# A change to a kernel

A Trainium2 kernel in raw Bass. Each change is traced through the code before it is run; then its result is given, and at the end why.

## The inputs

From the reference program:

~~~python
kernel_name = 'mk_audio_tower_d2_tok_audfeat1024_r4_3ebbc2'
~~~

The reference program's inputs, by name, type and shape:

~~~text
x: float32 [64, 375, 256]
L0_tok_conv_w: float32 [256, 256, 2]
L0_tok_conv_b: float32 [256]
L0_tok_ln_gamma: float32 [256]
L0_tok_ln_beta: float32 [256]
L0_attn_qkv_proj: float32 [768, 256]
L0_attn_qkv_bias: float32 [768]
L0_attn_out_proj: float32 [256, 256]
L0_attn_out_bias: float32 [256]
L0_ffn_w_gate: float32 [704, 256]
L0_ffn_w_up: float32 [704, 256]
L0_ffn_w_down: float32 [256, 704]
L1_attn_omega: float32 [64, 64]
L1_attn_wq: float32 [1024, 256]
L1_attn_wk: float32 [1024, 256]
L1_attn_wv: float32 [1024, 256]
L1_attn_wo: float32 [256, 1024]
L1_attn_bo: float32 [256]
L1_ffn_ln_gamma: float32 [256]
L1_ffn_ln_beta: float32 [256]
L1_ffn_fc1_q: int32 [256, 1024]
L1_ffn_fc1_scales: float32 [2, 1024]
L1_ffn_fc1_bias: float32 [1024]
L1_ffn_fc2_q: int32 [1024, 256]
L1_ffn_fc2_scales: float32 [8, 256]
L1_ffn_fc2_bias: float32 [256]
~~~

## The kernel

This version passes the check below. Parts that the changes do not touch are left out, as marked.

~~~python
import numpy as np
from contextlib import ExitStack
import concourse.bass as bass
from concourse import mybir
fp32 = mybir.dt.float32
fp32r = mybir.dt.float32r
int32 = mybir.dt.int32
ALU = mybir.AluOpType
ACT = mybir.ActivationFunctionType
AX = mybir.AxisListType
BATCH, SEQ, DM = 64, 375, 256
TOK = (SEQ + 1) // 2
EPS = 1e-5
KC = DM // 128
# ... lines 15 to 19 left out
BLOCK = 16
F0C = [(c * 128, min(128, F0 - c * 128)) for c in range((F0 + 127) // 128)]
GROUPS = (F0 + 127) // 128
# ... lines 23 to 38 left out
NT = QT * 128
# ... lines 40 to 47 left out
def wait_for(eng, sem, count, last, per=1):
    if isinstance(count, int):
        count = min(count, last)
        if count <= 0:
            return
    eng.wait_ge(sem, count * per)
class Steps:
    def __init__(self, eng, sem, tile, per):
        self.eng, self.sem, self.base, self.n, self.per = eng, sem, tile * per, 0, per
    def add(self, instruction):
        instruction.then_inc(self.sem, 1)
        self.n += 1
    def wait(self):
        self.eng.wait_ge(self.sem, self.base + self.n)
# ... lines 62 to 64 left out
    def end(self):
        assert self.n == self.per, (self.n, self.per)
# ... lines 67 to 81 stand in the diff
                             small[:rows, k, :nb].unsqueeze(2).broadcast_to([rows, nb, BLOCK]), ALU.mult)
def fp4_round2(dve, st, v, m, out):
    st.add(dve.scalar_tensor_tensor(v, m, MAGIC, v, ALU.max, ALU.subtract))
    st.wait()
    st.add(dve.scalar_tensor_tensor(out, m, MAGIC, v, ALU.max, ALU.subtract))
# ... lines 87 to 104 left out
def layer0(nc, x, conv_w, conv_b, tok_g, tok_b, qkv_w, q_b, k_b, v_b, out_w, out_b, gate_w, up_w, down_w,
           h2_dram, ident, eps, exponent, w1, w1_loaded, wq, wk, wv, wo):
    with ExitStack() as ctx:
        def sb(name, shape, dt=fp32):
            return ctx.enter_context(nc.sbuf_tensor(name, shape, dt))
        def sem(name):
            return ctx.enter_context(nc.semaphore(name))
        conv_sb = sb("conv_sb", [128, 2 * KC, DM])
# ... lines 113 to 124 stand in the diff
        ln1 = sb("ln1", [128, DM])
        ln1T = sb("ln1T", [128, KC, 128])
# ... lines 127 to 137 left out
        ln2 = sb("ln2", [128, DM])
        xq = sb("xq", [128, DM])
        xqT = sb("xqT_hi", [128, KC, 128], fp32r), sb("xqT_lo", [128, KC, 128], fp32r)
# ... lines 141 to 147 stand in the diff
        binade_x, small_x = sb("binade_x", [128, DM]), sb("small_x", [128, 3, DM // BLOCK])
        stats, moments, rstd = sb("stats", [128, 3, 6]), sb("moments", [128, 3, 2]), sb("rstd", [128, 3, 1])
        nbias = sb("nbias", [128, 3, 1])
        psum = [ctx.enter_context(nc.psum_tensor(f"bank{i}", [128, 512], fp32)) for i in range(2)]
        tp, cv = psum
        sc = ctx.enter_context(nc.psum_tensor("sc", [128, 2, 512], fp32))
        pt = ctx.enter_context(nc.psum_tensor("pt", [128, 2, 512], fp32))
# ... lines 155 to 160 stand in the diff
        wraw = {"gate": sb("graw", [128, GROUPS, DM]), "up": sb("uraw", [128, GROUPS, DM]), "down": sb("draw", [128, KC, F0])}
        wflat = {n: t[:].rearrange("p j k -> p (j k)") for n, t in wraw.items()}
        width = {"gate": GROUPS * DM, "up": GROUPS * DM, "down": KC * F0}
        wsmall_t = {n: sb(f"{n}_small", [128, 3, width[n] // BLOCK]) for n in wraw}
# ... lines 165 to 176 stand in the diff
        def exists(t, lag):
            return not isinstance(t, int) or 0 <= t - lag < TILES
        def wait(eng, name, count, per=1):
            wait_for(eng, S[name], count, TILES, per)
        def wait_step(eng, name, tile, per, k):
            if isinstance(tile, int) and not 0 <= tile < TILES:
# ... lines 183 to 185 left out
        def bank_free(eng, t, prior, others):
            for name, tile, per, k in prior + (others if isinstance(t, int) else []):
                wait_step(eng, name, tile, per, k)
# ... lines 189 to 202 left out
        with nc.Block() as block:
# ... lines 204 to 210 stand in the diff
                    wait(sp, "h2_ready", w + 1)
                    for j in range(2):
                        dst = h2_dram[:, bass.ds(2 * w + j, 1), :].rearrange("b a d -> b (a d)")
                        sp.dma_start(dst, h2[par][64 * j:64 * j + 64, :]).then_inc(S[f"h2_stored{par}"], 16)
# ... lines 215 to 219 left out
                def weights(t):
                    if t == 0:
                        sp.dma_start(conv_sb[:], conv_w.rearrange("(c p) n -> p c n", p=128)).then_inc(wconv, 16)
                        load(0, 0)
                        for n, src in (("gate", gate_w), ("up", up_w)):
                            rows = 128 * (GROUPS - 1)
                            sp.dma_start(wraw[n][:, 0:GROUPS - 1, :], src[0:rows, :].rearrange("(j p) k -> p j k", p=128))\
                                .then_inc(W[n]["loaded"], 16)
                            sp.dma_start(wraw[n][0:LAST, GROUPS - 1, :], src[rows:F0, :]).then_inc(W[n]["loaded"], 16)
                            if n == "gate":
                                for dst, v in ((convb_bc, conv_b), (tokg_bc, tok_g), (tokb_bc, tok_b)):
                                    sp.dma_start(dst[:], row_bc(v, 128)).then_inc(wsmall, 16)
                                for dst, v in ((qb_col, q_b), (kb_col, k_b), (vb_col, v_b)):
                                    sp.dma_start(dst[:], v).then_inc(wsmall, 16)
                                for dst, v in ((q_sb, qkv_w[0]), (k_sb, qkv_w[1]), (v_sb, qkv_w[2])):
                                    sp.dma_start(dst[:], v.rearrange("(c p) n -> p c n", p=128)).then_inc(wqkv, 16)
                                sp.dma_start(outw_sb[:], out_w.rearrange("(c p) n -> p c n", p=128)).then_inc(wout, 16)
                                sp.dma_start(outb_bc[:], row_bc(out_b, 128)).then_inc(wout, 16)
                        sp.dma_start(wraw["down"][:], down_w.rearrange("(c p) k -> p c k", p=128)).then_inc(W["down"]["loaded"], 16)
                    if t == 5:
                        for dst, v in (("wq_sb", wq), ("wk_sb", wk), ("wv_sb", wv), ("wo_sb", wo)):
                            sp.dma_start(w1[dst][:], v.rearrange("(c p) n -> p c n", p=128)).then_inc(w1_loaded, 16)
                slots(sp, slot, weights)
                for par in range(2):
                    wait_stored(sp, "h2_stored", TILES - 2 + (TILES + par) % 2, par)
            @block.tensor
            def _(pe):
# ... lines 247 to 251 left out
                def v_product(t):
# ... lines 253 to 259 left out
                                                 start=c == 0, stop=c == KC - 1)
# ... lines 261 to 270 stand in the diff
                              [("attT_copied", t - 3, 1, 1), ("xqT_split", t - 4, 1, 1)])
                    wait(pe, "xq_ready", t - 2)
                    transposes(tp, [(128 * c, xq[:, 128 * c:128 * (c + 1)]) for c in range(KC)], "xq_transposed")
                def scores(t):
                    if isinstance(t, int) and t == 1:
                        pe.wait_ge(wfold, 6 + 2 * KC)
                    wait(pe, "qk_copied", t, QK)
                    wait(pe, "att_step", t - 1, ATT)
                    pe.sem_inc(S["scores_seen"], 1)
# ... lines 280 to 291 left out
                def gate(t, r):
                    if isinstance(t, int) and t == 3 and r == 0:
                        pe.wait_ge(wlow, 8)
# ... lines 295 to 306 left out
                def att_transpose(t):
                    bank_free(pe, t, [("xqT_split", t - 3, 1, 1)],
                              [("ln1T_copied", t - 1, 1, 1), ("attT_copied", t - 3, 1, 1)])
                    wait(pe, "att_step", t - 1, ATT)
                    av = att[:].rearrange("p h d -> p (h d)")
# ... lines 312 to 319 stand in the diff
                    last.then_inc(S["hq_transposed"], 1)
                def outproj(t):
                    bank_free(pe, t, [("y_step", t, YS, 1)], [("h2_ready", t - 5, 1, 1), ("h1_step", t - 3, H1S, 1)])
                    wait(pe, "attT_copied", t - 1)
                    for c in range(KC):
                        last = pe.matmul(cv[:, 0:DM], attT[:, c, :], outw_sb[:, c, :], start=c == 0, stop=c == KC - 1)
# ... lines 326 to 335 stand in the diff
                              [("xqT_split", t - 3, 1, 1), ("ln1T_copied", t - 1, 1, 1)])
                    wait(pe, "ln1_ready", t + 1)
                    transposes(tp, [(128 * c, ln1[:, 128 * c:128 * (c + 1)]) for c in range(KC)], "ln1_transposed")
# ... lines 339 to 345 stand in the diff
                                            P[:, 2 * i:2 * i + 2, :], ident[:])
                    last.then_inc(S["p_transposed"], 1)
                def qk_product(t):
                    if isinstance(t, int) and t == 0:
                        value_bias()
                        pe.wait_ge(wqkv, 16 * 3)
                    bank_free(pe, t, [("hh_step", t - 3, HH, 3)], [("qk_copied", t - 1, QK, QK)])
# ... lines 353 to 359 left out
                def pv_product(t, par):
                    wait(pe, "PT_copied", t)
# ... lines 362 to 409 left out
                def weight_rows(n, c, h):
                    for j in range(3 * h, 3 * h + 3):
                        rows = 128 if j < GROUPS - 1 else LAST
                        o = 128 * (j - 3 * h)
                        last = pe.transpose(pt[:, h, o:o + rows], wraw[n][0:rows, j, 128 * c:128 * (c + 1)],
                                            ident[0:rows, 0:rows])
                    last.then_inc(wtrans, 1)
# ... lines 417 to 423 stand in the diff
                    for c in range(KC):
                        last = pe.matmul(sc[:, 0, 0:DM], vb_wide[:, c, :], outw_sb[:, c, :], start=c == 0, stop=c == KC - 1)
                    last.then_inc(vbias, 1)
                def weight_jobs(n):
                    i = ("gate", "up").index(n)
                    pe.wait_ge(W[n]["ready"], 1)
                    pe.wait_ge(S["PT_copied"], 1)
                    for k in range(2 * KC):
                        if 4 * i + k >= 2:
                            pe.wait_ge(wlow, 4 * i + k - 1)
                        weight_rows(n, k // 2, k % 2)
                def down_jobs():
                    pe.wait_ge(W["down"]["ready"], 1)
                    pe.wait_ge(S["PT_copied"], 3)
# ... lines 438 to 444 stand in the diff
                        last.then_inc(wtrans, 1)
                slots(pe, slot, weights)
            @block.scalar
            def _(act):
                def copy(dst, src, done):
                    act.activation(dst, src, ACT.Copy).then_inc(S[done], 1)
# ... lines 451 to 464 left out
                def h1_copy(t, par):
                    wait_step(act, "h1_step", t - 3, H1S, 1)
                    wait(act, "h2_ready", t - 4)
                    copy(h1b[par][:], h1[par][:], "h1b_ready")
# ... lines 469 to 484 left out
                def att_copy(t):
                    wait(act, "att_transposed", t - 1)
                    wait(act, "outproj_done", t - 2)
                    copy(attT[:], tp[:, 0:256], "attT_copied")
                def exponentials(t):
                    wait(act, "shift_step", t, SHIFT)
                    act.activation(P[:], P[:], ACT.Exp, scale=SCALE0).then_inc(S["probs_ready"], 1)
# ... lines 492 to 499 stand in the diff
                    copy(ln1T[:], tp[:, 0:256], "ln1T_copied")
                    if isinstance(t, int) and t == 0:
                        weight_magnitude("gate")
                def probs_copy(t):
                    wait(act, "p_transposed", t)
                    wait(act, "pv_done", t - 1)
                    copy(PT[:].rearrange("p i t -> p (i t)"), pt[:].rearrange("p a b -> p (a b)"), "PT_copied")
# ... lines 507 to 509 left out
                def hq_magnitude(t):
                    wait(act, "hv_ready", t - 2)
                    wait(act, "hqb_step", t - 3, ROUND2_OPS)
                    magnitude(binade[:], hh[:], "habs_ready")
# ... lines 514 to 519 left out
                def ln0_normalize(t):
                    wait(act, "rs0", t + 1, 4)
                    wait(act, "gb_step", t, 3)
                    wait(act, "ln1_ready", t)
                    normalize(h0[:], y0[:], 0, "ln0")
                def ln1_normalize(t):
                    wait(act, "rs1", t + 1, 4)
                    wait(act, "ln1_transposed", t)
                    normalize(ln1[:], h0[:], 1, "ln1_ready")
                def ln2_normalize(t, par):
# ... lines 530 to 540 stand in the diff
                        down_copy()
                    if exists(t, 3):
# ... lines 543 to 553 left out
                    if isinstance(t, int) and t == 2:
                        weight_high("up")
                    if exists(t, 0):
# ... lines 557 to 572 stand in the diff
                    if isinstance(t, int) and t == 0:
                        weight_magnitude("up")
                    if isinstance(t, int) and t == 2:
                        weight_magnitude("down")
                def weight_magnitude(n):
                    act.wait_ge(W[n]["scaled"], 1)
# ... lines 579 to 584 stand in the diff
                    return slice(384 * h, min(F0, 384 * (h + 1)))
                def weight_high(n):
                    i = ("gate", "up").index(n)
                    for k in range(2 * KC):
# ... lines 589 to 591 left out
                        copy_weight((gate_w0, up_w0)[i][0][:, c, w], pt[:, h, 0:w.stop - w.start])
                def down_copy():
                    for c in range(KC):
                        k = slice(128 * c, 128 * (c + 1))
                        for h in range(2):
# ... lines 597 to 604 stand in the diff
            @block.vector
            def _(dve):
                def row_statistics(st, k, src):
                    st.wait()
                    st.add(dve.bn_stats(stats[:, k, :], src))
                def row_moments(st, k):
                    st.wait_alone(S["stats_seen"])
                    st.add(dve.bn_aggr(moments[:, k, :], stats[:, k, :]))
                    st.end()
                def hq_round(z):
                    wait(dve, "habs_ready", z + 1)
                    wait(dve, "hq_transposed", z)
# ... lines 617 to 619 left out
                def conv_read(t):
                    wait(dve, "conv_done", t + 1)
                    wait(dve, "ln0", t)
                    st = Steps(dve, S["y_step"], t, YS)
# ... lines 624 to 649 left out
                def hq_scales(z):
                    wait(dve, "hq_ready", z)
# ... lines 652 to 655 left out
                def h1_add(y, par):
                    wait(dve, "outproj_done", y + 1)
                    wait(dve, "gb_step", y + 1, 3)
                    wait(dve, "h1b_ready", y - 1)
                    st = Steps(dve, S["h1_step"], y, H1S)
                    st.add(dve.tensor_tensor(h1[par][:], cv[:, 0:DM], h0b[par][:], ALU.add))
                    return st
                def h2_add(w, par):
                    wait(dve, "down_done", w + 1)
# ... lines 665 to 676 stand in the diff
                def xq_round(y, st):
                    wait(dve, "xabs_ready", y + 1)
                    wait(dve, "xq_transposed", y)
                    fp4_round2(dve, st, ln2[:], binade_x[:], xq[:])
                    st.end()
                def att_divide(y):
# ... lines 683 to 686 left out
                    st.add(dve.reciprocal(rden[:], o[:, :, D0]))
                    st.wait()
                    st.add(dve.tensor_tensor(att[:], o[:, :, 0:D0], rden[:].unsqueeze(2).broadcast_to([128, H0, D0]),
                                             ALU.mult))
                    st.end()
                def xq_low(t):
# ... lines 693 to 698 stand in the diff
                    n_st.add(dve.bn_stats(stats[:, 1, :], h0[:]))
                    return n_st
                def slot(t, par):
# ... lines 702 to 706 left out
                    if exists(t, 0):
# ... lines 708 to 723 stand in the diff
                        dve.wait_ge(vbias, 1)
                        dve.tensor_tensor(outb_bc[:], outb_bc[:], sc[:, 0, 0:DM], ALU.add).then_inc(wfold, 1)
                        weight_scales("up", 2)
                        weight_round("gate")
                    if isinstance(t, int) and t == 1:
                        dve.wait_ge(S["rs1"], 4 * 2)
# ... lines 730 to 734 left out
                    if isinstance(t, int) and t == 2:
                        weight_low("up")
                    if exists(t, 3):
                        glu_gate(t - 3, 1)
# ... lines 739 to 748 stand in the diff
                        att_divide(t - 1)
                    if isinstance(t, int) and t == 2:
# ... lines 751 to 764 left out
                def weights(t):
                    if t == 0:
                        for n in ("gate", "up"):
                            dve.memset(wraw[n][LAST:128, GROUPS - 1, :], 0.0).then_inc(wpad, 1)
# ... lines 769 to 776 left out
                        for kk in range(2):
# ... lines 778 to 783 stand in the diff
                        dve.tensor_tensor(rowmask[:], eighths[:, 0:4], eighths[:, 4:8], ALU.add).then_inc(wfold, 1)
                        dve.wait_ge(wfold, 5 + KC)
                        for c in range(KC):
                            dve.tensor_scalar(kb_masked[:, c, :], rowmask[:], kb_col[:, c:c + 1], None, ALU.mult)\
                                .then_inc(wfold, 1)
                        weight_scales("gate", 2)
                def weight_low(n):
                    i = ("gate", "up").index(n)
                    for k in range(2 * KC):
# ... lines 793 to 795 left out
                        hi, lo = (x[:, c, w] for x in (gate_w0, up_w0)[i])
# ... lines 797 to 802 stand in the diff
                def rsqrt(t, k):
                    name = f"rs{k}"
                    pool.tensor_tensor(rstd[:, k, :], moments[:, k, 1:2], eps[:, 0:1], ALU.add).then_inc(S[name], 1)
                    pool.tensor_scalar(nbias[:, k, :], moments[:, k, 0:1], -1.0, None, ALU.mult).then_inc(S[name], 1)
                    pool.wait_ge(S[name], 4 * t + 1)
# ... lines 808 to 813 stand in the diff
                        wait_step(pool, "h1_step", t - 3, H1S, 1)
                        pool.tensor_tensor(h0b[1 - par][:], h0[:], outb_bc[:], ALU.add).then_inc(S["gb_step"], 1)
                    if exists(t, 4):
                        wait(pool, "hqb_step", t - 3, ROUND2_OPS)
                        fp4_scaled(pool, hq[:], hq[:], small, 1, 128, F0).then_inc(S["hq_ready"], 1)
# ... lines 819 to 824 stand in the diff
                        pool.tensor_tensor(h0[:], h0[:], tokb_bc[:], ALU.add).then_inc(S["gb_step"], 1)
                        wait(pool, "st1", t + 1, ST1)
                        rsqrt(t, 1)
                    if isinstance(t, int) and t == 0:
# ... lines 829 to 836 left out
                    if exists(t, 3):
                        wait(pool, "hqa_step", t - 2, SCALE_OPS)
                        fp4_scaled(pool, hh[:], hh[:], small, 2, 128, F0).then_inc(S["hv_ready"], 1)
                    if exists(t, 2):
                        wait(pool, "xq_step", t - 1, XQ)
                        fp4_scaled(pool, xq[:], xq[:], small_x, 1, 128, DM).then_inc(S["xq_ready"], 1)
                def weight_scaled(n):
                    pool.wait_ge(W[n]["scales"], SCALE_OPS)
                    fp4_scaled(pool, wflat[n], wflat[n], wsmall_t[n], 2, 128, width[n]).then_inc(W[n]["scaled"], 1)
                def weight_values(n):
                    pool.wait_ge(W[n]["round"], ROUND2_OPS)
                    fp4_scaled(pool, wflat[n], wflat[n], wsmall_t[n], 1, 128, width[n]).then_inc(W[n]["ready"], 1)
                def weights(t):
                    if t == 0:
# ... lines 851 to 860 left out
                                           pattern=[[-D0, 8]], channel_multiplier=1).then_inc(wconst, 1)
# ... lines 862 to 867 stand in the diff
                        pool.wait_ge(wfold, 6 + 2 * KC)
# ... lines 869 to 871 left out
def product3(pe, out, lhs, rhs, start, stop):
    pe.matmul(out, lhs[0], rhs[1], start=start, stop=False)
    pe.matmul(out, lhs[1], rhs[0], start=False, stop=False)
    return pe.matmul(out, lhs[0], rhs[0], start=False, stop=stop)
def layer1(nc, omega, bo, ln_g, ln_b, fc1_q, fc1_s, fc1_b, fc2_q, fc2_s, fc2_b, h2_dram, out, ident, eps, exponent,
           w1, w1_memory, w1_loaded):
    GCH = SLOTS * CH
    with ExitStack() as ctx:
        def sb(name, shape, dt=fp32):
            return ctx.enter_context(nc.sbuf_tensor(name, shape, dt))
        def split(name, shape):
            return sb(name + "_hi", shape, fp32r), sb(name + "_lo", shape, fp32r)
        def sem(name):
            return ctx.enter_context(nc.semaphore(name))
# ... lines 886 to 896 left out
        cload, cconst, cstep, csplit = sem("cload"), sem("cconst"), sem("cstep"), sem("csplit")
        czero = sem("czero")
        q1_loaded, q2_loaded, s2_loaded = sem("q1_loaded"), sem("q2_loaded"), sem("s2_loaded")
        with ExitStack() as tmp:
# ... lines 901 to 905 left out
            with nc.Block() as block:
                @block.sync
                def _(sp):
                    sp.dma_start(q1[:], fc1_q.rearrange("(c p) n -> p c n", p=GROUP)).then_inc(q1_loaded, 16)
                    sp.dma_start(q2[:], fc2_q.rearrange("(c p) n -> p c n", p=GROUP)).then_inc(q2_loaded, 16)
                    sp.dma_start(w2[:].rearrange("p c n -> p (c n)"),
                                 row_bc(fc2_s.rearrange("c n -> (c n)"), 128)).then_inc(s2_loaded, 16)
                    for dst, src in ((bo_bc, bo), (lng_bc, ln_g), (lnb_bc, ln_b), (fc2b_bc, fc2_b)):
                        sp.dma_start(dst[:], row_bc(src, 128)).then_inc(cload, 16)
                    sp.dma_start(fc1b[:], fc1_b).then_inc(cload, 16)
                    sp.dma_start(fc1s[:], fc1_s).then_inc(cload, 16)
                    sp.wait_ge(cconst, 1)
                    for h in range(2):
                        p = slice(64 * h, 64 * h + 64)
                        sp.dma_start(omega2[p, p], omega).then_inc(cload, 16)
# ... lines 921 to 944 left out
                def _(act):
                    def high(dst, src):
                        act.activation(dst, src, ACT.Copy).then_inc(csplit, 1)
# ... lines 948 to 957 left out
                def _(dve):
                    def low(dst, src, hi, n):
                        dve.wait_ge(csplit, n)
                        dve.tensor_tensor(dst[:], src, hi[:].bitcast(fp32), ALU.subtract).then_inc(cstep, 1)
# ... lines 962 to 970 left out
                    dve.tensor_scalar(fc1_w[:], q1[:], -128.0, None, ALU.add).then_inc(cstep, 1)
# ... lines 972 to 975 left out
                    dve.scalar_tensor_tensor(w2[:], q2[:], -128.0, w2[:], ALU.add, ALU.mult).then_inc(cstep, 1)
# ... lines 977 to 987 left out
        xT, hT = split("xT1", [128, KC, NT]), split("hT", [128, KC, NT])
# ... lines 989 to 1002 left out
        S = {n: sem(n) for n in (
# ... lines 1004 to 1013 left out
        def wait(eng, name, slot_count, per=1):
            wait_for(eng, S[name], slot_count, SLOTS, per)
# ... lines 1016 to 1040 left out
        def run_place(table, s, c, n, par, lag=0):
# ... lines 1042 to 1049 left out
        with nc.Block() as block:
            @block.sync
            def _(sp):
                def step(s, c, par):
                    if c == 1 and has_slot(s + 1):
                        wait(sp, "xn_ready", s + 1, QT)
                        wait(sp, "h3_start", s + 1)
# ... lines 1057 to 1062 left out
                    if c == 2 and has_slot(s - 3):
                        wait(sp, "out_ready", s - 2, 8)
# ... lines 1065 to 1071 left out
                for par in range(2):
                    sp.wait_ge(S[f"out_stored{par}"], 48 * ((SLOTS + 1 - par) // 2))
            @block.tensor
            def _(pe):
                read = [[], []]
                def bank_free(i):
                    for name, count in read[i]:
                        pe.wait_ge(S[name], count)
                    read[i].clear()
                def c1_qk(s, c, g):
                    if c == 0:
                        wait(pe, "xT_lo", s + 1, KC)
# ... lines 1084 to 1099 left out
                def c3_scores(g, b):
# ... lines 1101 to 1103 left out
                    pe.sem_inc(S["scores_seen"], 1)
# ... lines 1105 to 1224 left out
            def _(act):
                def copy(dst, src, done):
                    act.activation(dst, src, ACT.Copy).then_inc(S[done], 1)
# ... lines 1228 to 1298 left out
            def _(dve):
                def low(dst, src, hi, done):
                    dve.tensor_tensor(dst, src, hi.bitcast(fp32), ALU.subtract).then_inc(S[done], 1)
# ... lines 1302 to 1330 left out
                def xn_transpose(s):
                    for k in range(KC):
                        dve.wait_ge(S["xT_hi"], s * 2 + (k + 1))
# ... lines 1334 to 1338 left out
                def add_rows(s, j, dst, ready, added):
                    if j > 0:
                        dve.wait_ge(S[added], s * 8 + 2 * j)
                    for i, q in enumerate((slice(0, 2), slice(2, 3))):
                        dve.wait_ge(S[ready], s * 8 + (2 * j + (i + 1)))
                        d = dst[:, q, :].rearrange("p q d -> p (q d)")
                        dve.tensor_tensor(d, A_flat[:, DM * q.start:DM * q.stop], d, ALU.add).then_inc(S[added], 1)
# ... lines 1346 to 1353 left out
                def fc1(s, f):
                    dve.wait_ge(S["fc1_done"], s * (2 * FC) + (2 * f + 2))
                    dve.wait_ge(S[f"pre_step{f % 2}"], s * 8 + (2 * (f // 2) + 1))
                    dve.scalar_tensor_tensor(pre[f % 2][:], A[:, 1, 0:NT], fc1s[:, FC + f:FC + f + 1], pre[f % 2][:],
                                             ALU.mult, ALU.add).then_inc(S[f"pre_step{f % 2}"], 1)
                def fc1_y(s, f):
                    dve.wait_ge(S["tanh_done"], s * FC + (f + 1))
                    y = tanh_y[f % 2][:]
                    dve.scalar_tensor_tensor(y, y, 1.0, pre[f % 2][:], ALU.add, ALU.mult).then_inc(S["y_ready"], 1)
                def statistics(s, k, src, name):
# ... lines 1364 to 1366 left out
                    st.wait_alone(S["stats_seen"])
# ... lines 1368 to 1370 left out
                def normalize(s, k, dst, src, name):
                    for q in range(QT):
                        dve.tensor_scalar(dst[:, q, :], src[:, q, :], moments[:, k, q, 0:1], rstd[:, k, q:q + 1],
                                          ALU.subtract, ALU.mult).then_inc(S[name], 1)
# ... lines 1375 to 1506 left out
~~~

## The check

Each version is built for the chip and then run in the instruction-level simulator with its race detector on. The run must end, and the outputs must be finite and agree with the reference within bounds. A version can fail by a data race, a semaphore race, a deadlock, NaN or inf, wrong values, a read of memory that it has not written, or a refusal by the build. The simulator fills memory that was never written with NaN and refuses most reads of bytes that still belong to an earlier tile.

## Change 1, to the kernel above

~~~diff
--- before.py
+++ after.py
@@ -67,15 +67,19 @@
 def blocks(ap):
     return ap.rearrange("p (b k) -> p b k", k=BLOCK)
 SCALE_OPS, ROUND2_OPS = 4, 2
-def fp4_scales(dve, st, x, small, rows, width, gain=1.0):
+def fp4_amax(dve, st, x, small, rows, width):
+    st.add(dve.tensor_reduce(small[:rows, 0, :width // BLOCK], blocks(x), AX.X, ALU.max, apply_absolute_value=True))
+def fp4_inverse(dve, st, small, rows, width, gain=1.0):
     amax, scale, inv = (small[:rows, k, :width // BLOCK] for k in range(3))
-    st.add(dve.tensor_reduce(amax, blocks(x), AX.X, ALU.max, apply_absolute_value=True))
     st.wait()
     st.add(dve.tensor_scalar(scale, amax, 1.0 / (6.0 * gain), 1e-12, ALU.mult, ALU.max))
     st.wait()
     st.add(dve.tensor_scalar(inv, scale, gain * NUDGE, None, ALU.mult))
     st.wait()
     st.add(dve.reciprocal(inv, inv))
+def fp4_scales(dve, st, x, small, rows, width, gain=1.0):
+    fp4_amax(dve, st, x, small, rows, width)
+    fp4_inverse(dve, st, small, rows, width, gain)
 def fp4_scaled(eng, out, x, small, k, rows, width):
     nb = width // BLOCK
     return eng.tensor_tensor(blocks(out), blocks(x),
@@ -113,12 +117,14 @@
         q_sb, k_sb, v_sb = (sb(n, [128, KC, DM]) for n in ("q_sb", "k_sb", "v_sb"))
         outw_sb = sb("outw_sb", [128, KC, DM])
         gate_w0, up_w0 = (tuple(sb(f"{n}_{p}", [128, KC, F0], fp32r) for p in ("hi", "lo")) for n in ("gate", "up"))
-        down_sb = sb("down_sb", [128, len(F0C), DM])
+        down_w0 = tuple(sb(f"down_{p}", [128, len(F0C), DM], fp32r) for p in ("hi", "lo"))
         convb_bc, tokg_bc, tokb_bc, outb_bc = (sb(n, [128, DM]) for n in ("convb_bc", "tokg_bc", "tokb_bc", "outb_bc"))
         qb_col, kb_col, vb_col = (sb(n, [128, KC]) for n in ("qb_col", "kb_col", "vb_col"))
         vb_wide = sb("vb_wide", [128, KC, 128])
         eighths, rowmask, kb_masked = sb("eighths", [128, 8]), sb("rowmask", [128, 4]), sb("kb_masked", [128, KC, 4])
+        conv_w0 = tuple(sb(f"conv_{p}", [128, 2 * KC, DM], fp32r) for p in ("hi", "lo"))
         xT = [sb(f"xT{i}", [128, 2 * KC, 128]) for i in range(2)]
+        xTs = sb("xT_hi", [128, 2 * KC, 128], fp32r), sb("xT_lo", [128, 2 * KC, 128], fp32r)
         y0 = sb("y0", [128, DM])
         h0 = sb("h0", [128, DM])
         h0b = [sb(f"h0b{i}", [128, DM]) for i in range(2)]
@@ -141,7 +147,7 @@
         tanh_g = sb("tanh_g", [128, GW])
         hh = sb("hh", [128, F0])
         hq = sb("hq", [128, F0])
-        hqT = sb("hqT", [128, len(F0C), 128])
+        hqT = tuple(sb(f"hqT_{p}", [128, len(F0C), 128], fp32r) for p in ("hi", "lo"))
         h2 = [sb(f"h2_{i}", [128, DM]) for i in range(2)]
         binade = sb("binade", [128, F0])
         small = sb("small", [128, 3, 128])
@@ -155,6 +161,7 @@
         gu = ctx.enter_context(nc.psum_tensor("gu", [128, 2, 512], fp32))
         wconv, wsmall, wqkv, wout = sem("wconv"), sem("wsmall"), sem("wqkv"), sem("wout")
         wconst, vones, wfold, vbias = sem("wconst"), sem("vones"), sem("wfold"), sem("vbias")
+        wconv_hi, wconv_lo = sem("wconv_hi"), sem("wconv_lo")
         wpad, wtrans, whigh, wlow, wdown = sem("wpad"), sem("wtrans"), sem("whigh"), sem("wlow"), sem("wdown")
         W = {n: {k: sem(f"{n}_{k}") for k in ("loaded", "scales", "scaled", "abs", "round", "ready")}
              for n in ("gate", "up", "down")}
@@ -165,12 +172,12 @@
         wmag = {n: sb(f"{n}_mag", [128, width[n]]) for n in wraw}
         LAST = F0 - 128 * (GROUPS - 1)
         S = {n: sem(n) for n in (
-            "stats_seen", "scores_seen", "rs0", "rs1", "rs2", "x_loaded0", "x_loaded1", "conv_done", "y_step", "ln0", "gb_step", "st1",
+            "stats_seen", "scores_seen", "rs0", "rs1", "rs2", "x_loaded0", "x_loaded1", "x_high", "x_low", "conv_done", "y_step", "ln0", "gb_step", "st1",
             "ln1_ready", "ln1_transposed", "ln1T_copied", "qk_done", "v_done", "qk_copied", "vblk_ready",
             "scores_done", "shift_step", "probs_ready", "p_transposed", "PT_copied", "pv_done", "att_step",
             "att_transposed", "attT_copied", "outproj_done", "h1_step", "h1b_ready", "ln2_ready", "xq_step", "xabs_ready", "xq_ready",
             "xq_transposed", "xqT_copied", "xqT_split", "gate_done", "up_done", "tanh_done", "hh_step", "hqa_step", "hv_ready", "habs_ready", "hqb_step",
-            "hq_ready", "hq_transposed", "hqT_copied", "down_done", "h2_ready", "h2_stored0", "h2_stored1")}
+            "hq_ready", "hq_transposed", "hqT_copied", "hqT_split", "down_done", "h2_ready", "h2_stored0", "h2_stored1")}
         QK, YS, H1S, ST1, HH, SHIFT, ATT = KC + 4 * KC, 3, 3, 2, 4, 2, 2
         XM = SCALE_OPS + 1
         XQ = XM + ROUND2_OPS
@@ -204,7 +211,7 @@
             @block.sync
             def _(sp):
                 def load(t, par):
-                    wait(sp, "conv_done", t - 1)
+                    wait(sp, "x_low", t - 1)
                     sp.dma_start(xT[par][:].rearrange("p c t -> p (c t)"), x[bass.ds(t * 128, 128), :])\
                         .then_inc(S[f"x_loaded{par}"], 16)
                 def store(w, par):
@@ -261,10 +268,10 @@
                     last.then_inc(S["v_done"], 1)
                 def conv(t, par):
                     bank_free(pe, t, [("h2_ready", t - 5, 1, 1)], [("h1_step", t - 3, H1S, 1), ("y_step", t - 1, YS, 1)])
-                    pe.wait_ge(S[f"x_loaded{par}"], t * 8 + (16 - 8 * par))
+                    wait(pe, "x_low", t + 1)
                     for c in range(2 * KC):
-                        last = pe.matmul(cv[:, 0:DM], xT[par][:, c, :], conv_sb[:, c, :], start=c == 0,
-                                         stop=c == 2 * KC - 1)
+                        last = product3(pe, cv[:, 0:DM], [x[:, c, :] for x in xTs], [w[:, c, :] for w in conv_w0],
+                                        c == 0, c == 2 * KC - 1)
                     last.then_inc(S["conv_done"], 1)
                 def xq_transpose(t):
                     bank_free(pe, t, [("ln1T_copied", t - 1, 1, 1)],
@@ -312,8 +319,8 @@
                     transposes(tp, [(128 * c, av[:, 128 * c:128 * (c + 1)]) for c in range(KC)], "att_transposed")
                 def hq_transpose(t):
                     if isinstance(t, int) and t == 4:
-                        pe.wait_ge(wdown, 6)
-                    bank_free(pe, t, [("PT_copied", t - 2, 1, 1)], [("hqT_copied", t - 5, 2, 2)])
+                        pe.wait_ge(wlow, 8 + 6)
+                    bank_free(pe, t, [("PT_copied", t - 2, 1, 1)], [("hqT_split", t - 5, 2, 2)])
                     wait(pe, "hq_ready", t - 3)
                     for f, (o, w) in enumerate(F0C):
                         last = pe.transpose(pt[0:w, f // 4, 128 * (f % 4):128 * (f % 4 + 1)], hq[:, o:o + w], ident[:])
@@ -326,10 +333,10 @@
                     last.then_inc(S["outproj_done"], 1)
                 def down(t):
                     bank_free(pe, t, [("h1_step", t - 2, H1S, 1)], [("y_step", t, YS, 1), ("h2_ready", t - 5, 1, 1)])
-                    wait(pe, "hqT_copied", t - 3, 2)
+                    wait(pe, "hqT_split", t - 3, 2)
                     for f, (o, w) in enumerate(F0C):
-                        last = pe.matmul(cv[:, 0:DM], hqT[0:w, f, :], down_sb[0:w, f, :], start=f == 0,
-                                         stop=f == len(F0C) - 1)
+                        last = product3(pe, cv[:, 0:DM], [x[0:w, f, :] for x in hqT], [x[0:w, f, :] for x in down_w0],
+                                        f == 0, f == len(F0C) - 1)
                     last.then_inc(S["down_done"], 1)
                 def ln1_transpose(t):
                     bank_free(pe, t, [("attT_copied", t - 2, 1, 1)],
@@ -339,7 +346,7 @@
                 def p_transpose(t):
                     if isinstance(t, int) and t == 2:
                         pe.wait_ge(wlow, 8)
-                    bank_free(pe, t, [("hqT_copied", t - 4, 2, 2)], [("PT_copied", t - 2, 1, 1)])
+                    bank_free(pe, t, [("hqT_split", t - 4, 2, 2)], [("PT_copied", t - 2, 1, 1)])
                     wait(pe, "probs_ready", t)
                     for i in range(PAIRS):
                         last = pe.transpose(pt[:, i // 4, 128 * (i % 4):128 * (i % 4 + 1)],
@@ -417,7 +424,7 @@
                 def weights(t):
                     if t == 0:
                         pe.wait_ge(vones, 8)
-                        pe.wait_ge(wfold, 4)
+                        pe.wait_ge(wconv_lo, 1)
                 def value_bias():
                     pe.wait_ge(wfold, 4 + KC)
                     pe.wait_ge(wout, 32)
@@ -438,7 +445,7 @@
                     for k in range(2 * KC):
                         c, h = k // 2, k % 2
                         if k >= 2:
-                            pe.wait_ge(wdown, 2 * c - 1 if h == 0 else 3 * c)
+                            pe.wait_ge(wlow, 8 + (2 * c - 1 if h == 0 else 3 * c))
                         for f, (b, w) in list(enumerate(F0C))[3 * h:3 * h + 3]:
                             last = pe.transpose(pt[0:w, h, 128 * (f - 3 * h):128 * (f - 3 * h + 1)],
                                                 wraw["down"][:, c, b:b + w], ident[:])
@@ -492,8 +499,9 @@
                 def hq_copy(t):
                     wait(act, "hq_transposed", t - 3)
                     wait(act, "down_done", t - 4)
-                    copy(hqT[:, 0:5, :], pt[:].rearrange("p a b -> p (a b)")[:, 0:640], "hqT_copied")
-                    copy(hqT[0:64, 5, :], pt[0:64, 1, 128:256], "hqT_copied")
+                    copy(hqT[0][:, 0:5, :], pt[:].rearrange("p a b -> p (a b)")[:, 0:640].rearrange("p (f t) -> p f t", t=128),
+                         "hqT_copied")
+                    copy(hqT[0][0:64, 5, :], pt[0:64, 1, 128:256], "hqT_copied")
                 def ln1_copy(t):
                     wait(act, "ln1_transposed", t + 1)
                     wait(act, "v_done", t)
@@ -530,11 +538,19 @@
                     wait(act, "rs2", t - 1, 4)
                     wait(act, "xq_step", t - 2, XQ)
                     normalize(ln2[:], h1[par][:], 2, "ln2_ready")
+                def x_copy(t, par):
+                    act.wait_ge(S[f"x_loaded{par}"], t * 8 + (16 - 8 * par))
+                    wait(act, "conv_done", t)
+                    copy(xTs[0][:], xT[par][:], "x_high")
                 def slot(t, par):
                     if exists(t, 3):
                         xq_copy(t)
                     if exists(t, 1):
                         v_copy(t, 1 - par)
+                    if exists(t, 3):
+                        h1_copy(t, 1 - par)
+                    if exists(t, -1):
+                        x_copy(t + 1, 1 - par)
                     if isinstance(t, int) and t == 2:
                         weight_high("gate")
                     if isinstance(t, int) and t == 4:
@@ -557,16 +573,14 @@
                         ln1_normalize(t)
                     if exists(t, 2):
                         ln2_normalize(t, par)
-                    if exists(t, 3):
-                        h1_copy(t, 1 - par)
                     if exists(t, 0):
                         ln1_copy(t)
                     if exists(t, 1):
                         probs_copy(t)
+                    if exists(t, 3):
+                        hq_magnitude(t)
                     if exists(t, 2):
                         xq_magnitude(t)
-                    if exists(t, 3):
-                        hq_magnitude(t)
                     if exists(t, 0):
                         k_copy(t)
                         q_copy(t)
@@ -579,6 +593,9 @@
                     act.activation(wmag[n][:], wflat[n], ACT.Abs, scale=SLOPE).then_inc(W[n]["abs"], 1)
                 def weights(t):
                     if t == 0:
+                        x_copy(0, 0)
+                        act.wait_ge(wfold, 4)
+                        act.activation(conv_w0[0][:], conv_sb[:], ACT.Copy).then_inc(wconv_hi, 1)
                         act.wait_ge(wsmall, 16 * 6)
                         act.wait_ge(wfold, 5 + 2 * KC)
                 def split(h):
@@ -597,8 +614,8 @@
                             act.wait_ge(wtrans, 8 + 2 * c + h + 1)
                             o = pt[:, h, 0:384].rearrange("p (f k) -> p f k", k=128)
                             n = 3 - h
-                            act.activation(down_sb[:, 3 * h:3 * h + n, k], o[:, 0:n, :], ACT.Copy).then_inc(wdown, 1)
-                        act.activation(down_sb[0:LAST, 5, k], o[0:LAST, 2, :], ACT.Copy).then_inc(wdown, 1)
+                            act.activation(down_w0[0][:, 3 * h:3 * h + n, k], o[:, 0:n, :], ACT.Copy).then_inc(wdown, 1)
+                        act.activation(down_w0[0][0:LAST, 5, k], o[0:LAST, 2, :], ACT.Copy).then_inc(wdown, 1)
                 def copy_weight(dst, src):
                     act.activation(dst, src, ACT.Copy).then_inc(whigh, 1)
                 slots(act, slot, weights)
@@ -665,12 +682,14 @@
                     wait(dve, "h1b_ready", w + 1)
                     wait_stored(dve, "h2_stored", w - 2, par)
                     dve.tensor_tensor(h2[par][:], cv[:, 0:DM], h1b[par][:], ALU.add).then_inc(S["h2_ready"], 1)
-                def xq_scales(y):
+                def xq_amax(y):
                     wait(dve, "xq_ready", y)
                     wait(dve, "ln2_ready", y + 1)
                     st = Steps(dve, S["xq_step"], y, XQ)
-                    fp4_scales(dve, st, ln2[:], small_x, 128, DM)
+                    fp4_amax(dve, st, ln2[:], small_x, 128, DM)
                     return st
+                def xq_scales(st):
+                    fp4_inverse(dve, st, small_x, 128, DM)
                 def xq_scaled(st):
                     st.wait()
                     st.add(fp4_scaled(dve, ln2[:], ln2[:], small_x, 2, 128, DM))
@@ -693,6 +712,13 @@
                     wait(dve, "xqT_copied", t - 2)
                     dve.tensor_tensor(xqT[1][:], tp[:, 0:256].rearrange("p (c t) -> p c t", c=KC), xqT[0][:].bitcast(fp32),
                                       ALU.subtract).then_inc(S["xqT_split"], 1)
+                def hq_low(t):
+                    wait(dve, "hqT_copied", t - 3, 2)
+                    dve.tensor_tensor(hqT[1][:, 0:5, :],
+                                      pt[:].rearrange("p a b -> p (a b)")[:, 0:640].rearrange("p (f t) -> p f t", t=128),
+                                      hqT[0][:, 0:5, :].bitcast(fp32), ALU.subtract).then_inc(S["hqT_split"], 1)
+                    dve.tensor_tensor(hqT[1][0:64, 5, :], pt[0:64, 1, 128:256], hqT[0][0:64, 5, :].bitcast(fp32),
+                                      ALU.subtract).then_inc(S["hqT_split"], 1)
                 def ln0_statistics(t):
                     n_st = Steps(dve, S["st1"], t, ST1)
                     wait_step(dve, "gb_step", t, 3, 2)
@@ -708,16 +734,21 @@
                         row_moments(y_st, 0)
                     if isinstance(t, int) and t == 2:
                         weight_low("gate")
+                    if isinstance(t, int) and t == 4:
+                        down_low()
                     if exists(t, 1):
                         s_st = score_max(t - 1)
                         score_shift(t - 1, s_st)
                     if exists(t, 3):
                         glu_gate(t - 3, 0)
                         glu_up(t - 3, 0)
+                    if exists(t, 4):
+                        hq_low(t)
+                    if exists(t, 0):
+                        n_st = ln0_statistics(t)
                     if exists(t, 2):
                         h_st = h1_add(t - 2, par)
                     if exists(t, 0):
-                        n_st = ln0_statistics(t)
                         row_moments(n_st, 1)
                     if isinstance(t, int) and t == 0:
                         dve.wait_ge(wout, 32)
@@ -739,10 +770,12 @@
                         glu_up(t - 3, 1)
                         hq_scales(t - 3)
                     if exists(t, 2):
-                        x_st = xq_scales(t - 2)
-                        xq_scaled(x_st)
+                        x_st = xq_amax(t - 2)
                     if exists(t, 4):
                         h2_add(t - 4, par)
+                    if exists(t, 2):
+                        xq_scales(x_st)
+                        xq_scaled(x_st)
                     if exists(t, 2):
                         xq_round(t - 2, x_st)
                     if exists(t, 1):
@@ -778,6 +811,10 @@
                             for c in range(KC):
                                 w = conv_sb[:, kk * KC + c, c * 128:(c + 1) * 128]
                                 dve.scalar_tensor_tensor(w, ident[:], 0.5, w, ALU.mult, ALU.add).then_inc(wfold, 1)
+                        dve.wait_ge(wfold, 4)
+                        dve.wait_ge(wconv_hi, 1)
+                        dve.tensor_tensor(conv_w0[1][:], conv_sb[:], conv_w0[0][:].bitcast(fp32), ALU.subtract)\
+                            .then_inc(wconv_lo, 1)
                         dve.wait_ge(wsmall, 16 * 6)
                         for c in range(KC):
                             dve.tensor_copy(vb_wide[:, c, :], vb_col[:, c:c + 1].broadcast_to([128, 128])).then_inc(wfold, 1)
@@ -797,6 +834,14 @@
                         dve.tensor_tensor(lo, pt[:, h, 0:w.stop - w.start], hi.bitcast(fp32), ALU.subtract).then_inc(wlow, 1)
                 def split(h):
                     return slice(384 * h, min(F0, 384 * (h + 1)))
+                def down_low():
+                    for c in range(KC):
+                        k = slice(128 * c, 128 * (c + 1))
+                        for h, p, g, count in ((0, 128, slice(0, 3), 1), (1, 128, slice(3, 5), 3), (1, LAST, slice(5, 6), 3)):
+                            dve.wait_ge(wdown, 3 * c + count)
+                            hi, lo = (x[0:p, g, k] for x in down_w0)
+                            o = pt[0:p, h, 0:384].rearrange("p (f k) -> p f k", k=128)[:, g.start - 3 * h:g.stop - 3 * h, :]
+                            dve.tensor_tensor(lo, o, hi.bitcast(fp32), ALU.subtract).then_inc(wlow, 1)
                 slots(dve, slot, weights)
             @block.gpsimd
             def _(pool):
@@ -808,6 +853,10 @@
                     pool.tensor_tensor(rstd[:, k, :], rstd[:, k, :], exponent[:, 0:1], ALU.pow).then_inc(S[name], 1)
                     pool.wait_ge(S[name], 4 * t + 3)
                     pool.tensor_tensor(nbias[:, k, :], nbias[:, k, :], rstd[:, k, :], ALU.mult).then_inc(S[name], 1)
+                def x_low(t, par):
+                    wait(pool, "x_high", t + 1)
+                    pool.tensor_tensor(xTs[1][:], xT[par][:], xTs[0][:].bitcast(fp32), ALU.subtract)\
+                        .then_inc(S["x_low"], 1)
                 def slot(t, par):
                     if exists(t, 1):
                         pool.wait_ge(S["gb_step"], 3 * (t - 1) + 2)
@@ -819,6 +868,9 @@
                     if exists(t, 0):
                         wait(pool, "y_step", t + 1, YS)
                         rsqrt(t, 0)
+                    if exists(t, -1):
+                        x_low(t + 1, 1 - par)
+                    if exists(t, 0):
                         wait(pool, "ln0", t + 1)
                         pool.tensor_tensor(h0[:], h0[:], tokg_bc[:], ALU.mult).then_inc(S["gb_step"], 1)
                         pool.wait_ge(S["gb_step"], 3 * t + 1)
@@ -862,6 +914,7 @@
                         pool.wait_ge(wconst, 8)
                         pool.affine_select(out=eighths[:], in_=eighths[:], compare_op=ALU.is_ge, fill=0.0,
                                            base=D0 - 1, pattern=[[D0, 8]], channel_multiplier=-1).then_inc(wconst, 1)
+                        x_low(0, 0)
                         pool.wait_ge(wsmall, 16 * 6)
                     if t == 1:
                         weight_values("gate")
~~~

### Trace

1. Hunks in order.
- `fp4_scales` splits into `fp4_amax` and `fp4_inverse`.
- New SBUF: `down_w0`, `conv_w0`, `xTs`, and `hqT` as hi/lo pairs, all fp32r. New semaphores: `wconv_hi`, `wconv_lo`, `x_high`, `x_low`, `hqT_split`.
- SP: `load` waits `x_low` instead of `conv_done`.
- PE: `conv` and `down` use `product3`; `conv`, `hq_transpose`, `p_transpose`, `down`, `weights` and `down_jobs` wait on other names (`x_low`, `hqT_split`, `wconv_lo`, `wlow`).
- ACT: `hq_copy` goes to `hqT[0]`; new `x_copy`; `h1_copy` moves earlier; `hq_magnitude` goes before `xq_magnitude`; `weights` makes the conv high part; `down_copy` writes `down_w0[0]`.
- DVE: `xq_amax`/`xq_scales` stand around `h2_add`; new `hq_low` and `down_low`; `ln0_statistics` before `h1_add`; conv low part.
- Pool: new `x_low`, in the slot and in `weights`.

2. Does the split lose the wait between the reduce and the scale? The removed line is only `st.add(dve.tensor_reduce(...))`; the following `st.wait()` stays and is now the first statement of `fp4_inverse`. Between `xq_amax` and `xq_scales` stands `h2_add`, which touches `h2`, `cv` and `h1b`, not `small_x` or `xq_step`. Counts stay 4 scale steps, 1 scaled, 2 round: XQ = 7. Intact.

3. x path, tile 0. SP `load(0, 0)` gives `x_loaded0` = 16. ACT `x_copy(0,0)` waits `0*8+16` = 16; `wait(act,"conv_done",0)` returns at once. `x_high` = 1. Pool `x_low(0,0)` waits 1, writes `xTs[1]`, `x_low` = 1. PE `conv(0)` waits `t + 1` = 1. Tile 1 (par 1): 8+8 = 16 on `x_loaded1`. Tile 2: 16+16 = 32 on `x_loaded0`. Each matches its DMA count.

4. May `xTs` be overwritten while read? `x_copy(t)` waits `conv_done` ≥ t, so conv(t-1) is complete, and conv(t-1) itself waited for x_low(t-1), the other reader of `xTs[0]`. x_low(t) writes `xTs[1]` only after x_high(t), hence after conv(t-1). For the DMA buffer, `load(t)` waits `x_low` ≥ t-1, meaning tile t-2 on the same parity was read by Pool, and by ACT through `x_high`. The load wait is also later than ACT's wait on `x_loaded`, so the two increments are ordered.

5. Conv weights: `wfold` reaches 4 after 2·KC folds. ACT waits `wfold` 4, writes `conv_w0[0]`, gives `wconv_hi`; DVE waits it, writes `conv_w0[1]`, gives `wconv_lo`; PE waits `wconv_lo`. No later `wfold` increment can pass first, since DVE itself blocks on `wconv_hi`. ACT's wait on `x_loaded0` needs only SP. There is no ring here.

6. Does `product3` accumulate rightly? With `c == 0` only the first of three matmuls starts; the last stops at c = 3 for conv, f = 5 for down. One group of 256 columns lies in `cv`. In `down`, `w` = 64 for f = 5 (the hard-coded `0:64` and `LAST` agree), and both halves of `hqT` and `down_w0` are written on rows 0:64 of chunk 5; the unwritten rows are not read.

7. hq path. ACT makes two copies into `hqT[0]` (`hqT_copied` 2 per tile). `hq_low(t)` waits 2·(t-3), all of tile t-4, then subtracts with one PSUM input, giving `hqT_split` 2 per tile. Could ACT and DVE meet on a `pt` bank, which the Trainium skill's PSUM page makes an error even for two reads? ACT's next `pt` read is `probs_copy`, behind `p_transposed`, and `p_transpose` waits `("hqT_split", t-4, 2, 2)`. The next `hq_transpose` lists `hqT_split` too. WAR on `hqT[1]`: `hq_copy` waits `down_done` t-4, and `hq_low` follows it. Safe.

8. `down_low`, c = 0. ACT: h=0 gives `wdown` 1, h=1 gives 2, the LAST rows give 3. DVE reads bank 0 after 1, while ACT reads bank 1: different banks. DVE reads bank 1 only after 3. PE at k=2 (c=1, h=0) waits `wlow` 8+1 = 9, the bank-0 subtraction; k=3 waits 8+3 = 11, all of c=0. ACT c=1 waits `wtrans` 11, which comes after PE's `wlow` wait. DVE c=1 waits 4, then 6. Total `wlow` = 14, and `hq_transpose` at t = 4 waits `8 + 6`. Slices: g = 3:5 becomes 0:2, g = 5:6 becomes 2:3. All fit.

9. Deadlock at slot 4: PE's `down_jobs` now needs DVE, whose `down_low` follows `row_moments(y_st, 0)`, hence conv(4); ACT's `x_copy(5)` before `down_copy` also needs conv(4). Does PE issue conv(4) before `down_jobs`? The call site is left out. `weight_jobs("gate")` had the same need in the passing code, as its `wlow` waits come from `weight_low("gate")` after `row_moments`; and conv's bank list has the previous slot's `h2_ready` as `prior`, so conv is the first user of `cv` in a slot. That speaks for the order but does not print it.

10. `hq_low` before `ln0_statistics`: it needs ACT `hq_copy`, PE `hq_transpose`, Pool `hq_ready` for tile t-4. Pool does that near its slot start, before `rsqrt(t, 0)`. Would ACT reach `hq_copy` before something awaiting `ln0_statistics`, such as `ln1_normalize`? The position of the `hq_copy` call is not printed. `down` in the same slot waits for `h1_add`, after `hq_low`; `hq_copy` waits only `down_done` of the prior tile. No printed ring.

11. `ln0_statistics` before `h1_add`: it waits `gb_step` 3t+2 from Pool, which needs `ln0`, `y_step`, and now x_low(t+1), hence conv(t) and ACT's `h1_copy`. `h1_copy(t)` waits `h1_step` of tile t-3 and `h2_ready` ≥ t-4, both from slot t-1. None waits for `h1_add(t-2)`. `row_moments` still follows the `bn_stats` through `wait_alone`.

12. Does the earlier `h1_copy` free `h1` too soon? `h1_add(y)` waits `h1b_ready` y-1, the copy of tile y-2, in ACT slot y+1; `ln2_normalize` of tile y-2 was in slot y, earlier on the strict-FIFO ACT queue. `h1b` overwriting is guarded by `h2_ready`. Order preserved.

13. `xq_amax` before `h2_add`: it waits `ln2_ready`, from this slot; `h2_add(t-4)` is needed by ACT only in slot t+1, and by conv(t+1). `hq_magnitude` first needs `hv_ready`, which Pool issues before `xq_ready` and which depends on `hqa_step` from `hq_scales`, before `xq_amax`. No reversal.

14. Operands and space: Pool's `x_low` has SBUF operands only, writing fp32r; the Trainium skill does not say that Pool may not write this dtype. Added SBUF is 6144+8192+4096+3072 = 21504 bytes per partition; the total cannot be formed, with layer 1's held weights left out.

15. Weighing: every printed buffer, bank and count closes. The remaining doubts are the hidden PE and ACT call orders, Pool's fp32r output and the space. The riskiest new access is DVE's read of `pt` in `down_low` beside ACT's, closed by `dve.wait_ge(wdown, 3 * c + count)` and PE's `wlow` wait. The forecast is a pass, with deadlock as the first alternative.

Verdict before the run: it passes the check (chance of passing: 79 in 100).

### Result

The version passed the check. It also gave the right result on a Trainium2 chip.

## Why change 1 passed

A near version failed with a data race:

~~~text
PsumBankConflict: PSUM bank conflict (core 0): DVE READ(pt) and the earlier Activation READ(pt) both use PSUM bank 5, partitions 0-31, and nothing orders them: the earlier instruction is Activation instruction #108 and engine DVE is only synchronized with Activation instructions through #107.
Prior Instruction I-2433 : ACT Activation out=[dt.float32r@down_hi_set+1280:[[1536, 64], [1, 128]]] in=[dt.float32@pt_set+768:[[1024, 64], [1, 128]], 0, 1, 0] func=ActivationFunctionType.Copy  update:S[wdown]++1
[cut]
~~~

From that version to this one:

~~~diff
--- before.py
+++ after.py
@@ -838,5 +838,5 @@
                     for c in range(KC):
                         k = slice(128 * c, 128 * (c + 1))
-                        for h, p, g, count in ((0, 128, slice(0, 3), 1), (1, 128, slice(3, 5), 2), (1, LAST, slice(5, 6), 3)):
+                        for h, p, g, count in ((0, 128, slice(0, 3), 1), (1, 128, slice(3, 5), 3), (1, LAST, slice(5, 6), 3)):
                             dve.wait_ge(wdown, 3 * c + count)
                             hi, lo = (x[0:p, g, k] for x in down_w0)
~~~

The place most easily broken is bank 1 of `pt` in `down_low`. For each `c`, `down_copy` makes three ACT copies, each adding 1 to `wdown`: bank 0, then columns 0:256 of bank 1, then rows `0:LAST` of columns 256:384 of the same bank. `down_low` subtracts from the same areas on DVE. Its tuples `(1, 128, slice(3, 5), 3)` and `(1, LAST, slice(5, 6), 3)` wait for `3 * c + 3`, so both bank-1 copies are complete first. Bank 0 may be read at `3 * c + 1`, since ACT then reads another bank.

The near version had 2 as the count in the first h = 1 tuple. At c = 0 DVE could start after the second copy while the third still read the bank. The message names the pair: the ACT input `pt_set+768` on 64 partitions, output `down_hi_set+1280` (5 × 256, so c = 0), and DVE synchronized only through #107, not #108. The columns differ, but bank and partitions 0-31 are shared.

The PSUM page states the deciding rule, and the message agrees: two engines may not use one bank × quadrant at once, reads included. PE refills a bank only after `wlow` shows DVE's subtractions done: 9 for bank 0, 11 for bank 1.

The trace in hindsight. Step 8 decided it; its counts 1, 3, 3, then 4, 6, 6, and `wlow` 9, 11 and 14 recount correctly.
Step 2: "is now the first statement of `fp4_inverse`": the slice assignment `amax, scale, inv = ...` comes first; `st.wait()` is the first call that issues.
Step 10: "`hq_copy` waits only `down_done` of the prior tile": it also has `wait(act, "hq_transposed", t - 3)`.
Neither changes a conclusion.
Steps 9 and 10 rested on left-out call positions, step 14 on an unknown space total and Pool's fp32r output. The passing build and simulation settle these for this version; the correct chip run supports the Pool write there too.

To carry over. When a second engine is added to read a PSUM bank that another engine empties in several copies, check that its wait counts every copy touching that bank and quadrant (or that the copy itself waits for the second engine), not only the copy of the columns it needs.
